# A change to a kernel

A Trainium2 kernel in raw Bass. Each change is traced through the code before it is run; then its result is given, and at the end why.

## The inputs

The reference program's inputs, by name, type and shape:

~~~text
L0_attn_x: float32 [16, 512, 128]
L0_attn_Wq: float32 [128, 128]
L0_attn_bq: float32 [128]
L0_attn_Wk: float32 [128, 128]
L0_attn_bk: float32 [128]
L0_attn_Wv: float32 [128, 128]
L0_attn_bv: float32 [128]
L0_attn_Wo: float32 [128, 128]
L0_attn_bo: float32 [128]
L0_ffn_gate_w: float32 [8, 128]
L0_ffn_w1: float32 [8, 512, 128]
L0_ffn_w2: float32 [8, 128, 512]
L0_ffn_w3: float32 [8, 512, 128]
~~~

## The kernel

This version passes the check below. Parts that the changes do not touch are left out, as marked.

~~~python
from contextlib import ExitStack
import numpy as np
import concourse.bass as bass
from concourse import mybir
P = 128
NB, L, D = 16, 512, 128
NH = 16
DK = D // NH
NT = NB * L
QC = L // P
HG = 4
NG = NH // HG
VW = 32
# ... lines 14 to 26 left out
FIRST = 2 * ROUTED * L // TK - (E - 1)
# ... lines 28 to 34 left out
BIG = 3.0e38
def layer(nc, xT, x, wqT, wkT, wvT, woT, bq, bk, bv, bo, gateT, w1T, w3T, w2T, out):
    f32, bf16, i32 = mybir.dt.float32, mybir.dt.bfloat16, mybir.dt.int32
    ALU, ACT, AXX = mybir.AluOpType, mybir.ActivationFunctionType, mybir.AxisListType.X
    q_parts_d = nc.dram_tensor("q_parts_d", [2, PARTS, DK, NH * L], bf16).ap()
    k_parts_d = nc.dram_tensor("k_parts_d", [2, KPLANES, DK, NH * L], bf16).ap()
# ... lines 41 to 46 left out
    with ctx:
# ... lines 48 to 55 left out
        pt_flat = [sb(f"probs{n}", [P, HG * QC * L]) for n in range(2)]
        PT = [t[:, :].rearrange("p (j c q) -> p j c q", j=HG, c=QC) for t in pt_flat]
        xT_sb = [sb(f"xT{n}", [D, L]) for n in range(2)]
        x_sb = sb("x", [P, QC, D])
        wq_sb, wk_sb, wo_sb = (sb(n, [D, D]) for n in ("wq", "wk", "wo"))
# ... lines 61 to 71 left out
        maxima_sb = [sb(f"{n}_maxima", [P, MB, L], bf16) for n in "qk"]
        QM, KM = ([t[:, n, :] for n in range(MB)] for t in maxima_sb)
        full = [sb(f"full_{n}", [P, L]) for n in "qk"]
        qk_parts = [sb(f"{n}_parts", [P, PARTS, L], bf16) for n in "qk"]
        VE = [sb(f"values{n}", [P, QC, NH, VW]) for n in range(2)]
# ... lines 77 to 81 left out
        TN = sb("TN", [P, NG, L // VW, VW])
        recips = sb("recips", [P, 3, NG * QC * HG])
        T1, T2 = (sb(n, [P, NG, L // VW, DK]) for n in ("T1", "T2"))
        attn = sb("attn", [P, L // VW, NG, DK])
        attnT = sb("attnT", [D, L])
# ... lines 87 to 91 left out
        LL = sb("logits", [P, 2, QC, E])
# ... lines 93 to 97 left out
        H = sb("H", [P, 2, QC, E])
# ... lines 99 to 110 left out
        XE = [sb(f"sent{n}", [P, QC, 2, ROW]) for n in range(2)]
# ... lines 112 to 125 left out
        def psum(name, banks):
            return ctx.enter_context(nc.psum_tensor(name, [P, banks, L], f32))
# ... lines 128 to 132 left out
        RING, YRING = 6, 3
# ... lines 134 to 137 left out
        XGT = [parts_flat[1][:, n * TK:(n + 1) * TK] for n in range(2)]
# ... lines 139 to 144 left out
        HH = [carve(0, at + n * FC * TK, FC * TK).rearrange("p (c q) -> p c q", c=FC) for n in range(2)]
        at += 2 * FC * TK
        YO = [carve(0, at + n * TK, TK).rearrange("p (w d) -> p w d", w=HALVES) for n in range(YRING)]
        W1T, W3T = ([t[:, :] for t in ts] for ts in (xT_sb, full))
        up_ps, lin_ps = (mx_ps[:, 2 * n:2 * n + 2, :].rearrange("p k (c q) -> p (k c) q", q=TK) for n in range(2))
        y_ps = ring_ps[1][:, 0, :]
        def tile_by_expert(first, last):
            words = (last - first) * E
            return [parts_flat[0][0:1, n * words:(n + 1) * words].rearrange("p (t e) -> p t e", e=E) for n in range(2)]
        FRING, RRING, FSTATS = 8, 7, 4
        def carve3(n):
            return carve(1, n * L, L).rearrange("p (c d) -> p c d", c=QC)
        Y0, Y1 = ([carve3(FRING * k + n) for n in range(FRING)] for k in range(2))
        RES = [regions[3][:, n * L:(n + 1) * L].rearrange("p (c d) -> p c d", c=QC) for n in range(RRING)]
        def statistics(at, words):
            first = RRING * L + FSTATS * QC * at
# ... lines 161 to 166 left out
        SUMS_HELD = len(sum_ps)
# ... lines 168 to 175 left out
        s_split, s_split_step = sem("qk_split"), sem("qk_split_step")
        s_first_split, s_first_stored = sem("first_split"), [sem(f"first_{n}_stored") for n in "qk"]
        s_cleared = sem("values_and_rows_cleared")
        s_parts_stored, STORES = [sem(f"{n}_parts_stored") for n in "qk"], (16, 16 * 3)
        s_qk_loaded, UNIT_LOADS = [sem(f"qk_loaded{n}") for n in range(2 * NG)], 16 * 2
        s_maxima_in, MAXIMA_LOADS = [sem(f"maxima_operands_loaded{n}") for n in range(MB)], 16 * 2 * 2
        s_v_step = sem("values_without_key0")
        s_mx_ready, s_mx_done = sem("mx_ready"), sem("mx_done")
        s_m_split, s_m_split_step = sem("m_split"), sem("m_split_step")
        s_m_loaded = [sem(f"m_loaded{n}") for n in range(2)]
        s_ring_ready, s_ring_done = sem("ring_ready"), sem("ring_done")
        s_pv_ready, s_acc_drained = sem("pv_ready"), sem("acc_drained")
        s_norm, s_at = sem("norm_step"), sem("attn_transposed")
        s_xb, s_ysum = sem("x_plus_bo"), sem("residual_sum")
        s_ln, s_rstd = sem("ln_step"), sem("rstd_done")
        s_rt, s_expd, s_offs = sem("route_step"), sem("expd_done"), sem("offsets_step")
        s_sent_step, s_scattered = sem("sent_x"), sem("scattered")
        s_tab, s_tab_done = sem("table_step"), sem("table_done")
        s_ends, s_pad = sem("expert_ends"), sem("padding_stored")
        s_w13, s_w2 = sem("expert_weights_in"), sem("expert_weights_out")
        s_xg = [sem(f"xg_loaded{n}") for n in range(RING)]
        s_xb_in = [sem(f"row_blocks_loaded{n}") for n in range(BRING)]
        s_turned = sem("rows_turned")
        s_up, s_lin, s_silu, s_h = sem("up_ready"), sem("lin_ready"), sem("silu_done"), sem("h_done")
        s_w_copied = sem("tile_weights_copied")
        s_y_ready, s_y = sem("y_ready"), sem("y_drained")
        s_y_out = [sem(f"y_scattered{n}") for n in range(YRING)]
        s_f_in = [sem(f"final_loaded{n}") for n in range(FRING)]
        s_f_step, s_f_rstd, s_f_sum = sem("final_step"), sem("final_rstd"), sem("final_sum")
        s_f_norm = sem("final_norm")
        s_f_stored = [sem(f"final_stored{n}") for n in range(RRING)]
        s_f_vareps = sem("final_vareps")
        UNITS, STEPS = NB * NG, 2 * QC
        PERIODS = range(-2, NB * NG)
        def is_unit(u):
# ... lines 211 to 221 stand in the diff
        for what in BEFORE:
            ring_at[what] = ring_count
            ring_count += 1
        for p in PERIODS:
            for k in range(STEPS):
                if is_unit(p):
                    ring_at["st", p, 2 * k] = ring_count
                    ring_at["st", p, 2 * k + 1] = ring_count + 1
                    ring_count += 2
                if k == 1 and is_unit(p + 1):
                    ring_at["mT", p + 1] = ring_count
                    ring_count += 1
                if (p, k) in ONCE:
                    ring_at[ONCE[p, k]] = ring_count
                    ring_count += 1
                if p > -2 and (p % NG, k) in BEHIND:
                    name, off = BEHIND[p % NG, k]
                    if is_seq(p // NG + off):
                        ring_at[name, p // NG + off] = ring_count
                        ring_count += 1
        TAIL_RING = {(1, 1): ("px", NB - 2), (5, 0): ("wo0", NB - 1), (5, 1): ("wo1", NB - 1),
                     (15, 1): ("px", NB - 1)}
        TAIL = ring_count
# ... lines 245 to 252 stand in the diff
            return s_qk_loaded[u % (2 * NG)], UNIT_LOADS * (u // (2 * NG) + 1)
        def maxima_in(u):
            return s_maxima_in[u % MB], MAXIMA_LOADS * (u // MB + 1)
        def stored(b, which):
            return s_parts_stored[which], STORES[which] * (b + 1)
        def first_stored(which):
            return s_first_stored[which], 16 * (which + 1)
        def score_rows(t, g):
            return t[0:KR, HG * g:HG * (g + 1), :]
        def score_queries(b, g):
            return q_parts_d[b % 2, :, :, HG * g * L:HG * (g + 1) * L].rearrange("t d q -> (t d) q")\
                .unsqueeze(1).to_broadcast([PARTS * DK, PARTS, HG * L])
        def score_keys(b, g):
            first = k_parts_d[b % 2, 1:1 + PARTS, :, HG * g * L:HG * (g + 1) * L]
            return bass.AP(first.tensor, first.offset, [[NH * L, PARTS * DK], [DK * NH * L, PARTS], [1, HG * L]])
        def maxima_rows(t, u, r):
            return t[u % MB][r:P:2, :]
        def maxima_queries(u):
            b, g = divmod(u, NG)
            first = q_parts_d[b % 2, 0:2, :, HG * g * L:HG * (g + 1) * L]
            return bass.AP(first.tensor, first.offset, [[L, HG], [NH * L, 2 * DK], [1, L]])
        def maxima_keys(u, r):
            b, g = divmod(u, NG)
            first = k_parts_d[b % 2, r:r + 2, :, HG * g * L:HG * (g + 1) * L]
            return bass.AP(first.tensor, first.offset, [[L, HG], [NH * L, 2 * DK], [1, L]])
        def split_no(b, which):
            return 2 * (b - 1) + which
        def split_done(b, which):
            return (s_first_split, 8 - which) if b == 0 else (s_split, split_no(b, which) + 1)
        def halves(t):
            return HALVES if t < FULL else 1
        def rows_in(t):
            return s_xg[t % RING], 16 * (t // RING + 1)
        def blocks_in(t):
            return s_xb_in[t % BRING], 16 * (P // VW) * (t // BRING + 1)
# ... lines 288 to 297 left out
        def _(sp):
            def load_xT(b):
                if is_seq(b - 2):
                    sp.wait_ge(s_ring_ready, ring_at["v1", b - 2] + 1)
                sp.dma_start(xT_sb[b % 2][:, :], xT[:, b * L:(b + 1) * L]).then_inc(s_xT[b % 2], 16)
            load_xT(0)
            sp.dma_start(wk_sb[:, :], wkT).then_inc(s_weights_qk, 16)
# ... lines 305 to 312 left out
            def by_head(planes):
                return planes.rearrange("t d (h q) -> (d h) t q", q=L)
            def load_x(b):
                if is_seq(b - 1):
                    sp.wait_ge(s_ysum, b)
                sp.dma_start(x_sb[:, :, :], x_b[b]).then_inc(s_x, 16)
            def store_parts(b, which):
                sp.wait_ge(*split_done(b, which))
                if is_seq(b - 2):
# ... lines 322 to 341 left out
            def load_qk(u):
# ... lines 343 to 346 left out
                if is_unit(u - 2 * NG):
                    sp.wait_ge(s_ring_ready, ring_at["st", u - 2 * NG, 15] + 1)
# ... lines 349 to 360 left out
            def load_weights(u, s_loaded, *weights):
                sp.wait_ge(s_ring_ready, ring_at["st", u, 15] + 1)
                words = slice(E * F // NG * (u % NG), E * F // NG * (u % NG + 1))
# ... lines 364 to 387 left out
            for p in PERIODS[1:]:
# ... lines 389 to 391 left out
                if g == 1 and is_seq(b - 1):
                    load_x(b - 1)
                if g == 1 and is_seq(b + 2):
# ... lines 395 to 468 left out
        def _(pe):
            def ring_bank(*what):
                n = ring_at[what]
                if n >= 3:
                    pe.wait_ge(s_ring_done, n - 2 if n < TAIL else n)
                return bank_of(n)
            def maxima(u, c):
                n = QC * u + c
                if n >= 1:
                    pe.wait_ge(s_mx_done, n)
                if c == 0:
                    pe.wait_ge(*maxima_in(u))
                q, k = QM[u % MB], KM[u % MB]
                for j in range(HG):
                    rows = slice(VW * j, VW * (j + 1))
                    last = nc.tensor.matmul(mx_ps[:, j, :], q[rows, P * c:P * (c + 1)], k[rows, :], start=True, stop=True)
                last.then_inc(s_mx_ready, 1)
            def scores(u, i):
                b, g = divmod(u, NG)
                h, c = HG * g + i // QC, i % QC
                bank = ring_bank("st", u, i)
                if i == 0:
                    pe.wait_ge(*qk_loaded(u))
                    pe.wait_ge(s_m_loaded[u % 2], 16 * MR * (u // 2 + 1))
                nc.tensor.matmul(bank, KS[b % 2][0:KR + MR, h, P * c:P * (c + 1)],
                                 QS[b % 2][0:KR + MR, h, :], start=True, stop=True).then_inc(s_ring_ready, 1)
            def values(u, c):
                b, g = divmod(u, NG)
                if c == 0:
                    if u > 0:
                        pe.wait_ge(s_acc_drained, u)
                    pe.wait_ge(s_v_step, 3 * (b + 1))
                pe.wait_ge(s_ring_done, ring_at["st", u, (HG - 1) * QC + c] + 1)
                for j in range(HG):
                    last = nc.tensor.matmul(acc_ps[VW * j:VW * (j + 1), 0, :], VE[b % 2][:, c, HG * g + j, :],
                                            PT[u % 2][:, j, c, :], start=(c == 0), stop=(c == QC - 1))
                if c == QC - 1:
                    last.then_inc(s_pv_ready, 1)
            def negmax_to_rows(u):
                bank = ring_bank("mT", u)
                pe.wait_ge(s_mx_done, QC * (u + 1))
                nc.tensor.transpose(bank[0:HG * QC, 0:P], rowmax[u % 2][:, :], ident[:, :])\
# ... lines 511 to 523 stand in the diff
                    pe.wait_ge(s_woh, 1)
                    nc.tensor.matmul(bank[:, 0:E], centre[:, :], gate_sb[:, :], start=True, stop=True)
                    nc.tensor.transpose(bank[:, P:2 * P], wog_sb[:, 0:D], ident[:, :])
                    last = nc.tensor.transpose(bank[:, 2 * P:3 * P], bo_sb[:, :], ident[:, :])
                elif name == "gw":
                    pe.wait_ge(s_ring_done, ring_at["gc", b] + 1)
                    for n in range(2):
                        last = nc.tensor.matmul(bank[:, E * n:E * (n + 1)], ysum[:, n, :], wvg_sb[:, D:D + E],
                                                start=True, stop=True)
                elif name in ("v0", "v1"):
                    for i in range(QC // 2):
                        c = QC // 2 * int(name[1:]) + i
                        last = nc.tensor.matmul(bank[:, (D + E) * i:(D + E) * (i + 1)], xT_sb[b % 2][:, P * c:P * (c + 1)],
                                                wvg_sb[:, :], start=True, stop=True)
                elif name in ("wo0", "wo1"):
                    pe.wait_ge(s_at, b + 1)
                    if b == 0:
                        pe.wait_ge(s_ring_done, ring_at["gw", 0] + 1)
                    for i in range(QC // 2):
                        c = QC // 2 * int(name[2:]) + i
                        last = nc.tensor.matmul(bank[:, (D + E) * i:(D + E) * (i + 1)], attnT[:, P * c:P * (c + 1)],
                                                wog_sb[:, :], start=True, stop=True)
                elif name == "px":
                    pe.wait_ge(s_rt, RT * b + 12)
                    nc.tensor.matmul(bank[:, 0:QC * E], upper[:, :], Hs[:, :, :], start=True, stop=True)
                    last = nc.tensor.matmul(bank[:, QC * E:2 * QC * E], ones[:, :], Hs[:, :, :],
                                            start=True, stop=True)
                last.then_inc(s_ring_ready, 1)
            pe.wait_ge(s_pool_const, 1)
            spare = ones[:, :].bitcast(bf16)
            for n in range(WARMING[0]):
                nc.tensor.matmul(acc_ps[:, 0, 0:2 * P], spare[:, 0:P], spare[:, :], start=True, stop=True)
            for what in BEFORE:
                behind(*what)
            for n in range(WARMING[1]):
                nc.tensor.matmul(acc_ps[:, 0, 0:2 * P], spare[:, 0:P], spare[:, :], start=True, stop=True)
            for p in PERIODS:
                b, g = divmod(p, NG)
                for k in range(STEPS):
# ... lines 563 to 582 left out
                    if p > -2 and (g, k) in BEHIND:
                        name, off = BEHIND[g, k]
                        if is_seq(b + off):
                            behind(name, b + off)
            def tile_up(t):
# ... lines 588 to 591 left out
                for c in range(FC):
                    n = P * halves(t)
                    last = nc.tensor.matmul(up_ps[:, c, 0:n], W1T[t % 2][:, P * c:P * (c + 1)], XGT[t % 2][:, 0:n],
                                            start=True, stop=True)
                last.then_inc(s_up, 1)
            def tile_lin(t):
                pe.wait_ge(s_w_copied, 2 * t + 2)
                n = P * halves(t)
                for c in range(FC):
                    if t >= 1 and c % 2 == 0:
                        pe.wait_ge(s_h, 2 * (t - 1) + c // 2 + 1)
                    last = nc.tensor.matmul(lin_ps[:, c, 0:n], W3T[t % 2][:, P * c:P * (c + 1)], XGT[t % 2][:, 0:n],
                                            start=True, stop=True)
                    if c % 2 == 1:
                        last.then_inc(s_lin, 1)
            def tile_down(t):
                if t == 0:
                    pe.wait_ge(s_tab_done, 1)
                    pe.wait_ge(s_ring_done, TAIL)
# ... lines 611 to 617 left out
                for w in range(halves(t)):
                    at = TK * (t % 2) + D * w
                    for c in range(FC):
                        if w == 0 and c % 2 == 0:
                            pe.wait_ge(s_h, 2 * t + c // 2 + 1)
                        last = nc.tensor.matmul(y_ps[:, at:at + D], HH[t % 2][:, c, P * w:P * (w + 1)],
                                                W2[:, bass.ds(expert + c * D, D)], start=(c == 0), stop=(c == FC - 1))
                last.then_inc(s_y_ready, 1)
# ... lines 626 to 640 left out
                beside(t, 1)
            for n in range(IDLE):
                nc.tensor.matmul(acc_ps[:, 0, :], KS[1][:, 0, 0:P], KS[1][:, 0, :], start=True, stop=True)
            pe.wait_ge(s_y, TILES)
            for b in range(NB):
                pe.wait_ge(s_f_in[b % FRING], 16 * 2 * (b // FRING + 1))
                if b >= SUMS_HELD:
                    pe.wait_ge(s_f_norm, b - SUMS_HELD + 1)
                for n, part in enumerate((Y0, Y1)):
                    last = nc.tensor.matmul(sum_ps[b % SUMS_HELD], ident[:, :], part[b % FRING].rearrange("p c d -> p (c d)"),
                                            start=(n == 0), stop=(n == 1))
                last.then_inc(s_f_sum, 1)
        @block.scalar
        def _(act):
            nc.scalar.dma_start(wq_sb[:, :], wqT).then_inc(s_weights_qk, 16)
            for dst, src in ((bq_sb, bq), (bk_sb, bk)):
                nc.scalar.dma_start(dst[:, :], src).then_inc(s_biases_qk, 16)
            act.wait_ge(s_pool_const, 1)
            nc.scalar.activation(warm[:, :], ones[:, 0:1], ACT.Identity).then_inc(s_warm, 1)
            act.wait_ge(s_biases_qk, 16 * 2)
            def ring_bank(*what):
                act.wait_ge(s_ring_ready, ring_at[what] + 1)
                return bank_of(ring_at[what])
            def exp_chunk(u, i):
                if i == 0 and u >= 2:
                    act.wait_ge(s_pv_ready, u - 1)
                nc.scalar.activation(PT[u % 2][:, i // QC, i % QC, :], ring_bank("st", u, i),
                                     ACT.Exp, scale=SCALE).then_inc(s_ring_done, 1)
            def negmax_rows(u):
                if u >= 2:
                    act.wait_ge(s_m_split, u - 1)
                nc.scalar.activation(negmax[u % 2][:, :], ring_bank("mT", u)[0:HG * QC, 0:P], ACT.Copy)\
                  .then_inc(s_ring_done, 1)
            def behind(name, b):
                if name == "gc":
# ... lines 676 to 686 stand in the diff
                    done = nc.scalar.activation(ysum[:, 0:2, :], bank[:, P:3 * P].rearrange("p (n d) -> p n d", n=2), ACT.Copy)
                elif name == "gw":
                    nc.scalar.activation(wog_sb[:, D:D + E], bank[:, 0:E], ACT.Copy)
                    done = nc.scalar.activation(bog_sb[:, :], bank[:, E:2 * E], ACT.Copy)
                elif name in ("v0", "v1"):
                    chunks = slice(QC // 2 * int(name[1:]), QC // 2 * (int(name[1:]) + 1))
                    if b < 2:
                        act.wait_ge(s_cleared, b + 1)
                    if b >= 2:
                        act.wait_ge(s_pv_ready, NG * (b - 1))
                    if b >= 3:
                        act.wait_ge(s_pre, 2 * (b - 2))
                    rows = bank[:, 0:QC // 2 * (D + E)].rearrange("p (c d) -> p c d", c=QC // 2)
                    nc.scalar.activation(xgate[b % 3][:, chunks, :], rows[:, :, D:D + E], ACT.Copy)
                    done = nc.scalar.activation(VE[b % 2][:, chunks, :, DK:2 * DK],
                                                rows[:, :, 0:D].rearrange("p c (h d) -> p c h d", h=NH), ACT.Copy)
                elif name in ("wo0", "wo1"):
                    chunks = slice(QC // 2 * int(name[2:]), QC // 2 * (int(name[2:]) + 1))
                    if b > 0:
                        act.wait_ge(s_ysum, b)
                        act.wait_ge(s_pre, 2 * b)
                    done = nc.scalar.activation(attn_out[:, chunks, :], bank[:, 0:QC // 2 * (D + E)]
                                                .rearrange("p (c d) -> p c d", c=QC // 2), ACT.Copy)
                elif name == "px":
                    done = nc.scalar.activation(prefix[:, :, :, :], bank[:, 0:2 * QC * E]
                                                .rearrange("p (s c e) -> p s c e", s=2, c=QC), ACT.Copy)
                done.then_inc(s_ring_done, 1)
            def magnitudes(b):
                act.wait_ge(s_logits, b + 1)
                if b > 0:
                    act.wait_ge(s_rt, RT * b)
                nc.scalar.activation(mags[:, :, :], LL[:, 0, :, :], ACT.Abs).then_inc(s_mags, 1)
            def routing_exp(b):
                act.wait_ge(s_rt, RT * b + 8)
                nc.scalar.activation(expd[:, :, :, :], dist[:, :, :, :], ACT.Exp, scale=-1.0).then_inc(s_expd, 1)
            def normed_rows(b, c):
                if c == 0:
                    act.wait_ge(s_rstd, 4 * (b + 1))
                nc.scalar.activation(XE[b % 2][:, c, 0, 0:D], ysum[:, c, :], ACT.Identity, scale=rstd[:, c:c + 1],
# ... lines 726 to 735 left out
            for what in BEFORE:
# ... lines 737 to 740 left out
            for p in PERIODS:
                b, g = divmod(p, NG)
                for k in range(STEPS):
# ... lines 744 to 750 left out
                    if p > -2 and (g, k) in BEHIND:
                        name, off = BEHIND[g, k]
                        if is_seq(b + off):
                            behind(name, b + off)
                    if g == 0 and k % 2 == 1 and is_seq(b - 2):
                        normed_rows(b - 2, k // 2)
                    if (g, k) == (0, 2) and is_seq(b - 2):
                        magnitudes(b - 2)
                    if (g, k) == (0, 6) and is_seq(b - 2):
# ... lines 760 to 764 left out
                        copy_weights(0)
            for t in range(TILES):
                if is_tile(t + 1):
                    copy_weights(t + 1)
                if t == 0:
                    magnitudes(NB - 2)
                    routing_exp(NB - 2)
                act.wait_ge(s_up, t + 1)
                if t == 0:
                    act.wait_ge(s_pv_ready, UNITS - 1)
                n = P * halves(t)
                nc.scalar.activation(SG[t % 2][:, :, 0:n], up_ps[:, :, 0:n], ACT.Silu).then_inc(s_silu, 1)
                if t == 10:
                    magnitudes(NB - 1)
                if t in (2, 16):
                    for c in range(QC):
                        normed_rows(NB - 2 if t == 2 else NB - 1, c)
                if t == 13:
                    routing_exp(NB - 1)
                for place in range(2):
                    if (t, place) in TAIL_RING:
                        behind(*TAIL_RING[t, place])
            for b in range(NB):
                act.wait_ge(s_f_rstd, 3 * (b + 1))
                if b >= RRING:
                    act.wait_ge(s_f_stored[b % RRING], 16 * (b // RRING))
                for c in range(QC):
                    last = nc.scalar.activation(RES[b % RRING][:, c, :], sum_ps[b % SUMS_HELD][:, P * c:P * (c + 1)],
                                                ACT.Identity, scale=f_rstd[:, b % FSTATS, c:c + 1],
                                                bias=f_shift[:, b % FSTATS, c:c + 1])
                last.then_inc(s_f_norm, 1)
        @block.vector
        def _(dve):
            V = nc.vector
            two_ones = float(np.array([0x3F803F80], np.uint32).view(np.float32)[0])
# ... lines 800 to 806 stand in the diff
                dve.wait_ge(s_first_split, n + 2)
                V.tensor_copy(parts[:, 1, :], exact[:, :]).then_inc(s_first_split, 1)
            def rest(which):
                exact, parts = full[which], qk_parts[which]
                dve.wait_ge(s_first_split, 6 + (which == 0))
                V.tensor_tensor(parts[:, 2, :], exact[:, :], parts[:, 1, :], ALU.subtract).then_inc(s_first_split, 1)
            lead(0)
            lead(1)
            rest(1)
            rest(0)
            V.memset(regions[3][64:P, :], two_ones).then_inc(s_ones, 1)
            def maxima(u, c):
                n = QC * u + c
                if c == 0 and u >= 2:
                    dve.wait_ge(s_ring_ready, ring_at["mT", u - 2] + 1)
                dve.wait_ge(s_mx_ready, n + 1)
                V.tensor_reduce(rowmax[u % 2][:, :].rearrange("p (j c) -> p j c", c=QC)[:, :, c], mx_ps[:, :, :], axis=AXX,
                                op=ALU.max, negate=True).then_inc(s_mx_done, 1)
            def sums_by_query(u):
                b, g = divmod(u, NG)
                if g == 0 and b > 0:
                    dve.wait_ge(s_norm, NORM * (b - 1) + 7)
                dve.wait_ge(s_pv_ready, u + 1)
                V.transpose(TN[:, g, :, :].rearrange("p c v -> p (c v)"), acc_ps[:, 0, :]).then_inc(s_acc_drained, 1)
            SUMS = TN[:, :, :, :].rearrange("p g c v -> p (g c) v")
            def second_sums(b):
                dve.wait_ge(s_acc_drained, NG * (b + 1))
                dve.wait_ge(s_norm, NORM * b)
                V.scalar_tensor_tensor(out=recips[:, 1, :], in0=SUMS[:, :, 2 * DK], scalar=1e-9, in1=SUMS[:, :, 2 * DK + 1],
                                       op0=ALU.mult, op1=ALU.max).then_inc(s_norm, 1)
            def reciprocals(b):
                dve.wait_ge(s_norm, NORM * b + 2)
                V.reciprocal(recips[:, 0, :], recips[:, 0, :]).then_inc(s_norm, 1)
            def attn_to_rows(b):
                dve.wait_ge(s_norm, NORM * (b + 1))
                if b > 0:
                    dve.wait_ge(s_ring_ready, ring_at["wo1", b - 1] + 1)
# ... lines 844 to 860 left out
            def route(rb, step):
# ... lines 862 to 864 left out
                if step in (0, 6):
# ... lines 866 to 869 left out
                    done = V.tensor_reduce(top[:, s, :], LL[:, s, :, :], axis=AXX, op=ALU.max)
                elif step in (1, 7):
                    rt(step)
                    s = step // 6
                    done = V.scalar_tensor_tensor(out=dist[:, s, :, :], in0=LL[:, s, :, :], scalar=-1.0,
                                                  in1=per_chunk(top[:, s, :]), op0=ALU.mult, op1=ALU.add)
                elif step in (2, 8):
                    rt(step)
                    done = V.scalar_tensor_tensor(out=absl[:, :, :], in0=dist[:, step // 6, :, :], scalar=0.0,
                                                  in1=rev[:, :, :], op0=ALU.is_equal, op1=ALU.mult)
                elif step in (3, 9):
                    rt(step)
                    done = V.tensor_reduce(rank[:, :], absl[:, :, :], axis=AXX, op=ALU.max)
                elif step in (4, 10):
                    rt(step)
                    done = V.tensor_tensor(H1 if step == 4 else H2, absl[:, :, :], per_chunk(rank[:, :]), ALU.is_equal)
                elif step == 5:
                    rt(step)
                    done = V.scalar_tensor_tensor(out=L2, in0=H1, scalar=-BIG, in1=L1, op0=ALU.mult, op1=ALU.add)
                elif step == 11:
                    rt(step)
                    done = V.tensor_tensor(Hs[:, :, :], H1, H2, ALU.add)
                elif step == 12:
                    dve.wait_ge(s_mags, rb + 1)
                    done = V.tensor_tensor(factor[:, :, :, :], per_choice(mags[:, :, :]),
                                           top[:, :, :].unsqueeze(3).to_broadcast([P, 2, QC, E]), ALU.max)
                elif step == 13:
                    rt(step)
                    done = V.scalar_tensor_tensor(out=kept[:, :, :, :], in0=factor[:, :, :, :], scalar=JITTER2,
                                                  in1=dist[:, :, :, :], op0=ALU.mult, op1=ALU.is_ge)
                elif step == 14:
                    rt(step)
                    dve.wait_ge(s_expd, rb + 1)
                    done = V.tensor_tensor(factor[:, :, :, :], kept[:, :, :, :], expd[:, :, :, :], ALU.mult)
                elif step == 15:
                    rt(step)
                    done = V.tensor_reduce(wsum[:, :, :], factor[:, :, :, :], axis=AXX, op=ALU.add)
                elif step == 16:
                    rt(step)
                    if is_seq(rb - 2):
                        dve.wait_ge(s_scattered, SPARE + SENT * (rb - 1))
                    done = V.reciprocal(XE[par][:, :, :, D + 1].rearrange("p c s -> p s c"), wsum[:, :, :])
                elif step == 17:
                    dve.wait_ge(s_offs, OFFS * (rb + 1))
                    done = V.tensor_tensor(place[:, :, :], prefix[:, 0, :, :], offs[:, 0:QC, :], ALU.add)
                elif step == 18:
                    rt(step)
                    done = V.tensor_tensor(factor[:, :, :, :], H[:, :, :, :], per_choice(place[:, :, :]), ALU.mult)
                elif step == 19:
                    rt(step)
                    done = V.tensor_reduce(pos[par][:, :, :], factor[:, :, :, :], axis=AXX, op=ALU.max)
                done.then_inc(s_rt, 1)
# ... lines 922 to 937 left out
            def tile_places(first, last):
                ge, gn = tile_by_expert(first, last)
                which = slice(first, last)
                def by_tile(x):
                    return x.unsqueeze(1).to_broadcast([1, last - first, E])
# ... lines 943 to 945 left out
                tb(V.tensor_tensor(ge, tile_no[:, 0:last - first].unsqueeze(2).to_broadcast([1, last - first, E]),
                                   by_tile(cum), ALU.is_ge))
                tb(V.tensor_reduce(expert[:, which], ge, axis=AXX, op=ALU.add))
            def tile_steps(first, last):
                ge, gn = tile_by_expert(first, last)
                no = tile_step[:, 0:last - first]
                tb(V.tensor_tensor(gn, ge, move.unsqueeze(1).to_broadcast([1, last - first, E]), ALU.mult))
                tb(V.tensor_reduce(no, gn, axis=AXX, op=ALU.add))
            def tile_rows(first, last, rows):
                which = slice(first, last)
                no = tile_step[:, 0:last - first]
                tb(V.tensor_tensor(no, tile_no[:, 0:last - first], no, ALU.add))
                tb(V.tensor_tensor(no, no, start[:, 0:1].to_broadcast([1, last - first]), ALU.add))
# ... lines 959 to 992 left out
            for p in PERIODS:
                b, g = divmod(p, NG)
                for k in range(STEPS):
# ... lines 996 to 999 left out
                    if is_seq(b - 1):
# ... lines 1001 to 1014 left out
                    if is_seq(b - 2) and (g, k) in ROUTE and (p, k) not in LAST_ROUTES:
                        for step in ROUTE[g, k]:
                            route(b - 2, step)
                    if (g, k) == (3, 0) and is_seq(b - 1):
# ... lines 1019 to 1079 left out
            for t in range(TILES + 1):
# ... lines 1081 to 1086 left out
                if is_tile(t - 1):
# ... lines 1088 to 1091 left out
                    for w in range(halves(t - 1)):
                        at = TK * ((t - 1) % 2) + D * w
                        row = XG[(t - 1) % RING][:, w, :]
                        last = V.scalar_tensor_tensor(out=YO[(t - 1) % YRING][:, w, :], in0=y_ps[:, at:at + D],
                                                      scalar=row[:, D + 1:D + 2], in1=row[:, 0:D],
                                                      op0=ALU.mult, op1=ALU.add)
                    last.then_inc(s_y, 1)
                if is_tile(t):
                    dve.wait_ge(s_silu, t + 1)
                    n = P * halves(t)
                    for s in range(2):
                        part = slice(FC // 2 * s, FC // 2 * (s + 1))
# ... lines 1104 to 1122 left out
        def _(pool):
            G = nc.gpsimd
            step_of = [0]
            def cst(ins):
                step_of[0] += 1
                ins.then_inc(s_pool_const, 1)
                pool.wait_ge(s_pool_const, step_of[0])
            cst(G.memset(ones[:, :], 1.0))
            cst(G.affine_select(out=ident[:, :], in_=ones[:, :], compare_op=ALU.is_equal, fill=0.0, base=0,
                                pattern=[[-1, P]], channel_multiplier=1))
            cst(G.affine_select(out=upper[:, :], in_=ones[:, :], compare_op=ALU.is_gt, fill=0.0, base=0,
                                pattern=[[1, P]], channel_multiplier=-1))
            cst(G.tensor_scalar(centre[:, :], ident[:, :], -1.0 / D, 2.0, ALU.add, ALU.mult))
            cst(G.memset(minushalf[:, :], -0.5))
            cst(G.iota(rev[:, :, :], pattern=[[0, QC], [-1, E]], base=E, channel_multiplier=0,
                       allow_small_or_imprecise_dtypes=True))
            cst(G.iota(eoff[:, :], pattern=[[REGION // 64, E]], base=0, channel_multiplier=0,
                       allow_small_or_imprecise_dtypes=True))
            cst(G.tensor_scalar(eoff[:, :], eoff[:, :], 64.0, None, ALU.mult))
            cst(G.iota(partition[:, :], pattern=[[0, 1]], base=0, channel_multiplier=1,
                       allow_small_or_imprecise_dtypes=True))
            cst(G.tensor_scalar(notkey0[:, :], partition[:, :], 0.0, None, ALU.is_gt))
            cst(G.iota(dest[:, :, :], pattern=[[NT, 2], [P, QC]], base=0, channel_multiplier=1,
                       allow_small_or_imprecise_dtypes=True))
            cst(G.iota(tile_no[:, :], pattern=[[1, TILES]], base=0, channel_multiplier=0,
                       allow_small_or_imprecise_dtypes=True))
            cst(G.memset(padrow[:, :], 0.0))
            cst(G.memset(padrow[:, D:D + 1].bitcast(i32), SKIP))
            G.memset(rank[:, :], 0.0).then_inc(s_const, 1)
            def split_negmax(u):
                pool.wait_ge(s_ring_done, ring_at["mT", u] + 1)
                if u >= 2:
                    pool.wait_ge(s_m_loaded[u % 2], 16 * MR * (u // 2))
                G.tensor_copy(negmax_parts[u % 2][:, 0, :], negmax[u % 2][:, :]).then_inc(s_m_split_step, 1)
                pool.wait_ge(s_m_split_step, u + 1)
                G.tensor_tensor(negmax_parts[u % 2][:, 1, :], negmax[u % 2][:, :], negmax_parts[u % 2][:, 0, :],
                                ALU.subtract).then_inc(s_m_split, 1)
# ... lines 1160 to 1166 stand in the diff
                G.tensor_copy(parts[:, 0, :], exact[:, :]).then_inc(s_split_step, 1)
                pool.wait_ge(s_split_step, 3 * n + 1)
                G.tensor_tensor(exact[:, :], exact[:, :], parts[:, 0, :], ALU.subtract).then_inc(s_split_step, 1)
            def split_rest(b, which):
                n = split_no(b, which)
                exact, parts = full[which], qk_parts[which]
                pool.wait_ge(s_split_step, 3 * n + 2)
                G.tensor_copy(parts[:, 1, :], exact[:, :]).then_inc(s_split_step, 1)
                pool.wait_ge(s_split_step, 3 * n + 3)
                G.tensor_tensor(parts[:, 2, :], exact[:, :], parts[:, 1, :], ALU.subtract).then_inc(s_split, 1)
            def values_with_bias(b):
                VEb = VE[b % 2]
                pool.wait_ge(s_ring_done, ring_at["v1", b] + 1)
                if b == 0:
                    pool.wait_ge(s_weights, s_weights_last)
                G.tensor_tensor(VEb[:, :, :, 0:DK], VEb[:, :, :, DK:2 * DK],
                                bv_sb[:, :].rearrange("p (h d) -> p h d", h=NH).unsqueeze(1)
                                           .to_broadcast([P, QC, NH, DK]), ALU.add).then_inc(s_v_step, 1)
            def values_without_key0(b):
                VEb = VE[b % 2]
                pool.wait_ge(s_v_step, 3 * b + 1)
                G.tensor_scalar(VEb[:, 0, :, DK:2 * DK], VEb[:, 0, :, 0:DK], notkey0[:, 0:1], None,
                                ALU.mult).then_inc(s_v_step, 1)
                G.tensor_copy(VEb[:, 1:QC, :, DK:2 * DK], VEb[:, 1:QC, :, 0:DK]).then_inc(s_v_step, 1)
            SUMS = TN[:, :, :, :].rearrange("p g c v -> p (g c) v")
            z = SUMS[:, :, 2 * DK]
            product, second, inverse2 = (recips[:, n, :] for n in range(3))
            def by_head(t):
                return t[:, :, :, :].rearrange("p g c d -> p (g c) d")
            def per_head(n):
                return recips[:, n, :].unsqueeze(2).to_broadcast([P, NG * L // VW, DK])
            def product_of_sums(b):
                pool.wait_ge(s_norm, NORM * b + 1)
                G.tensor_tensor(product, second, z, ALU.mult).then_inc(s_norm, 1)
            def normalise_second(b):
# ... lines 1202 to 1221 left out
            def residual(b):
                pool.wait_ge(s_ring_done, ring_at["wo1", b] + 1)
# ... lines 1224 to 1253 left out
            def finish_sent(b):
# ... lines 1255 to 1260 left out
                G.tensor_scalar(dest[:, :, :], dest[:, :, :], float(L), None, ALU.add).then_inc(s_sent_step, 1)
            def count_rows(b):
                pool.wait_ge(s_ring_done, ring_at["px", b] + 1)
# ... lines 1264 to 1286 left out
                cst(G.tensor_scalar(VE[n][:, 0, :, 2 * DK + 1], VE[n][:, 0, :, 2 * DK + 1], notkey0[:, 0:1],
                                    None, ALU.mult))
                G.memset(XE[n][:, :, :, :], 0.0).then_inc(s_cleared, 1)
            def beside_reduction(p, w):
                if is_unit(p + 2):
                    pool.wait_ge(s_mx_ready, QC * (p + 2) + w + 1)
            def chunk(n):
                return n // QC, range(n % QC, n % QC + 1)
            def scatter_chunk(b, n):
                if is_seq(b):
                    scatter(b, *chunk(n))
            pool.wait_ge(*split_done(0, 0))
            clear(0)
            clear(1)
            values_with_bias(0)
            values_without_key0(0)
            split_lead(1, 0)
            split_rest(1, 0)
            beside_reduction(-1, 1)
            split_negmax(0)
            split_lead(1, 1)
            split_rest(1, 1)
            for p in PERIODS[2:]:
                b, g = divmod(p, NG)
                if p == 2:
                    store_spare_rows()
                if g == 0:
                    beside_reduction(p, 0)
                    if is_seq(b + 2):
                        split_lead(b + 2, 0)
                    beside_reduction(p, 1)
                    if is_unit(p + 1):
                        split_negmax(p + 1)
                    scatter_chunk(b - 3, 0)
                    beside_reduction(p, 2)
                    if is_seq(b + 2):
                        split_rest(b + 2, 0)
                    beside_reduction(p, 3)
                    if is_seq(b + 2):
                        split_lead(b + 2, 1)
                    scatter_chunk(b - 3, 1)
                elif g == 1:
                    beside_reduction(p, 0)
                    if is_seq(b - 2):
                        finish_sent(b - 2)
                    scatter_chunk(b - 3, 2)
                    beside_reduction(p, 1)
                    if is_unit(p + 1):
                        split_negmax(p + 1)
                    if is_seq(b - 1):
                        product_of_sums(b - 1)
                    scatter_chunk(b - 3, 3)
                    beside_reduction(p, 2)
                    if is_seq(b - 1):
                        normalise_second(b - 1)
                    beside_reduction(p, 3)
                    if is_seq(b - 1):
                        normalise_first(b - 1)
                    scatter_chunk(b - 3, 4)
                elif g == 2:
                    beside_reduction(p, 0)
                    if is_seq(b - 1):
                        normalised_sum(b - 1)
                    scatter_chunk(b - 3, 5)
                    beside_reduction(p, 1)
                    if is_unit(p + 1):
                        split_negmax(p + 1)
                    if is_seq(b - 2):
                        count_rows(b - 2)
                    beside_reduction(p, 2)
                    if is_seq(b + 2):
                        split_rest(b + 2, 1)
                    scatter_chunk(b - 3, 6)
                    beside_reduction(p, 3)
                    if is_seq(b - 1):
                        add_bo(b - 1)
                    scatter_chunk(b - 3, 7)
                else:
                    beside_reduction(p, 0)
                    if is_seq(b - 1):
                        residual(b - 1)
# ... lines 1368 to 1370 left out
                    if is_seq(b + 1):
                        values_with_bias(b + 1)
                    beside_reduction(p, 2)
                    if is_seq(b + 1):
                        values_without_key0(b + 1)
                    beside_reduction(p, 3)
                    if is_seq(b - 1):
# ... lines 1378 to 1428 left out
def kernel(**inputs):
# ... lines 1430 to 1452 left out
    return r.results[0]["out"].reshape(NB, L, D)
~~~

## The check

Each version is built for the chip and then run in the instruction-level simulator with its race detector on. The run must end, and the outputs must be finite and agree with the reference within bounds. A version can fail by a data race, a semaphore race, a deadlock, NaN or inf, wrong values, a read of memory that it has not written, or a refusal by the build. The simulator fills memory that was never written with NaN and refuses most reads of bytes that still belong to an earlier tile.

## Change 1, to the kernel above

~~~diff
--- before.py
+++ after.py
@@ -211,11 +211,11 @@
             return 0 <= u < UNITS
         def is_seq(b):
             return 0 <= b < NB
-        BEHIND = {(0, 3): ("k1", 2), (1, 3): ("v0", 1), (1, 5): ("v1", 1), (1, 7): ("px", -2),
-                  (2, 5): ("wo0", -1), (2, 7): ("wo1", -1), (3, 3): ("q0", 3), (3, 5): ("q1", 3), (3, 7): ("k0", 3)}
-        BEFORE = (("q0", 0), ("q1", 0), ("k0", 0), ("k1", 0))
+        BEHIND = {(0, 3): ("k1", 2), (0, 5): ("k2", 2), (1, 3): ("v0", 1), (1, 5): ("v1", 1), (1, 7): ("px", -2),
+                  (2, 3): ("q0", 3), (2, 5): ("wo0", -1), (2, 7): ("wo1", -1), (3, 3): ("q1", 3), (3, 5): ("q2", 3), (3, 7): ("k0", 3)}
+        BEFORE = (("q0", 0), ("q1", 0), ("q2", 0), ("k0", 0), ("k1", 0), ("k2", 0))
         ONCE = {(-2, 1): ("gc", 0), (-2, 2): ("gw", 0), (-2, 3): ("v0", 0), (-2, 4): ("v1", 0), (-2, 5): ("q0", 1),
-                (-2, 6): ("q1", 1), (-2, 7): ("k0", 1), (-1, 0): ("k1", 1)}
+                (-2, 6): ("q1", 1), (-2, 7): ("q2", 1), (-1, 0): ("k0", 1), (-1, 2): ("k1", 1), (-1, 3): ("k2", 1)}
         ROUTE = {(0, 0): range(0, 3), (0, 2): range(3, 6), (0, 4): range(6, 9), (1, 0): range(9, 10), (1, 4): range(10, 13),
                  (2, 0): range(13, 16), (2, 4): range(16, 19), (3, 0): range(19, 20)}
         ring_at, ring_count = {}, 0
@@ -245,8 +245,9 @@
         for what in TAIL_RING.values():
             ring_at[what] = ring_count
             ring_count += 1
-        def half(name):
-            return slice(L // 2 * int(name[1]), L // 2 * (int(name[1]) + 1))
+        def third(name):
+            edges = (0, 176, 344, L)
+            return slice(edges[int(name[1])], edges[int(name[1]) + 1])
         def bank_of(n):
             return ring_ps[n % 3 if n < TAIL else 2][:, 0, :]
         def qk_loaded(u):
@@ -511,13 +512,13 @@
                   .then_inc(s_ring_ready, 1)
             def behind(name, b):
                 bank = ring_bank(name, b)
-                if name in ("q0", "q1", "k0", "k1"):
+                if name in ("q0", "q1", "q2", "k0", "k1", "k2"):
                     if name == "q0":
                         pe.wait_ge(s_xT[b % 2], 16 * (b // 2 + 1))
                         if b == 0:
                             pe.wait_ge(s_weights_qk, s_weights_qk_last)
-                    last = nc.tensor.matmul(bank[:, 0:L // 2], (wq_sb if name[0] == "q" else wk_sb)[:, :],
-                                            xT_sb[b % 2][:, half(name)], start=True, stop=True)
+                    last = nc.tensor.matmul(bank[:, third(name)], (wq_sb if name[0] == "q" else wk_sb)[:, :],
+                                            xT_sb[b % 2][:, third(name)], start=True, stop=True)
                 elif name == "gc":
                     pe.wait_ge(s_weights, s_weights_last)
                     pe.wait_ge(s_const, 1)
@@ -676,11 +677,11 @@
                     act.wait_ge(s_weights, s_weights_last)
                     nc.scalar.activation(wog_sb[:, 0:D], wo_sb[:, :], ACT.Copy, scale=0.5).then_inc(s_woh, 1)
                 bank = ring_bank(name, b)
-                if name in ("q0", "q1", "k0", "k1"):
+                if name in ("q0", "q1", "q2", "k0", "k1", "k2"):
                     which = int(name[0] == "k")
                     if b > 0:
                         act.wait_ge(*split_done(b - 1, which))
-                    done = nc.scalar.activation(full[which][:, half(name)], bank[:, 0:L // 2], ACT.Identity,
+                    done = nc.scalar.activation(full[which][:, third(name)], bank[:, third(name)], ACT.Identity,
                                                 bias=(bq_sb, bk_sb)[which][:, 0:1])
                 elif name == "gc":
                     nc.scalar.activation(wvg_sb[:, D:D + E], bank[:, 0:E], ACT.Copy)
@@ -800,7 +801,7 @@
             V.memset(regions[2][64:P, :], two_ones).then_inc(s_ones, 1)
             def lead(which):
                 exact, parts, n = full[which], qk_parts[which], 3 * which
-                dve.wait_ge(s_ring_done, ring_at[("q1", "k1")[which], 0] + 1)
+                dve.wait_ge(s_ring_done, ring_at[("q2", "k2")[which], 0] + 1)
                 V.tensor_copy(parts[:, 0, :], exact[:, :]).then_inc(s_first_split, 1)
                 dve.wait_ge(s_first_split, n + 1)
                 V.tensor_tensor(exact[:, :], exact[:, :], parts[:, 0, :], ALU.subtract).then_inc(s_first_split, 1)
@@ -1160,7 +1161,7 @@
             def split_lead(b, which):
                 n = split_no(b, which)
                 exact, parts = full[which], qk_parts[which]
-                pool.wait_ge(s_ring_done, ring_at[("q1", "k1")[which], b] + 1)
+                pool.wait_ge(s_ring_done, ring_at[("q2", "k2")[which], b] + 1)
                 pool.wait_ge(*stored(b - 1, which))
                 if b == 1:
                     pool.wait_ge(*first_stored(which))
~~~

### Trace

1. The diff, in its order.
- Hunk 1: `BEHIND`, `BEFORE` and `ONCE` go from two to three Q and K projections per sequence. `("q0", 3)` moves from key `(3, 3)` to `(2, 3)`, `q1` to `(3, 3)`, `q2` takes `(3, 5)`, `k0` stays at `(3, 7)`, `k1` at `(0, 3)`, and `k2` takes `(0, 5)`. This renumbers `ring_at` for `s_ring_ready` and `s_ring_done`.
- Hunk 2: `half` becomes `third`, with edges 0, 176, 344, 512.
- Hunk 3: the tensor engine writes `bank[:, third(name)]` of a ring PSUM bank from `xT_sb[b % 2]`.
- Hunk 4: the scalar engine drains the same columns into `full[which]`.
- Hunks 5 and 6: `lead` and `split_lead` wait for `q2`/`k2` instead of `q1`/`k1`.

2. Columns. The thirds are 0:176, 176:344 and 344:512, with widths 176, 168 and 168, which sum to 512. The output starts at fp32 column 0, 176 or 344 of one 2 KiB bank and ends at 512 at most, so no matmul leaves its bank. The moving width is below 512. The drain reads `bank[:, third(name)]`, the columns just written. With all three pieces run, `full` is completely covered.

3. Ring protocol. Is each new piece counted on both sides? `behind` on the tensor engine ends in `last.then_inc(s_ring_ready, 1)`, and on the scalar engine in `done.then_inc(s_ring_done, 1)`. Before reuse, `pe.wait_ge(s_ring_done, n - 2 ...)` holds ring entry n until entry n-3 is drained, with banks n % 3. For `BEFORE` the entries are 0 to 5: k0 is entry 3 in bank 0 and waits for 1, which is the drain of q0. That bank is safe under any renumbering, as long as engine order equals `ring_at` order. Part of both engine loops is left out, but the printed `BEHIND` branches use the same test.

4. Start-up splits. `lead(0)` waits for `ring_at["q2", 0] + 1` = 3, and `lead(1)` for `ring_at["k2", 0] + 1` = 6. Each covers all three drains of its tensor, because the scalar engine drains in ring order with one increment per drain. This closes for sequence 0.

5. Sequence 1 through `ONCE`. The keys are (-2,5) q0, (-2,6) q1, (-2,7) q2, (-1,0) k0, (-1,2) k1 and (-1,3) k2. All six pieces are present. Key (-1,3) also meets `BEHIND[(3, 3)]`, since divmod(-1, 4) = (-1, 3). The ring numbering puts `ONCE` before `BEHIND`, so k2 of sequence 1 comes before q1 of sequence 2. On the pool, `split_lead(1, 0)` waits for q2 and `split_lead(1, 1)` for k2.

6. A middle trip, b = 4 (p = 16 to 19). Entries are k1 of 6 at (0,3), k2 of 6 at (0,5), q0 of 7 at (2,3), q1 of 7 at (3,3), q2 of 7 at (3,5) and k0 of 7 at (3,7). Can q0 of 7 overwrite `full[0]` before the split of 6 ends? The scalar engine waits for `split_done(6, 0)`, that is `s_split` >= 11. The pool runs `split_rest(b + 2, 0)` in g = 0, ahead of g = 2, so the wait is met and protects the buffer. For k0 of 7 the wait is 12, which `split_rest(6, 1)` provides in g = 2, before (3,7). `split_lead(6, 1)` in g = 0 now waits for k2 at (0,5). The printed code shows no tensor work before (0,5) that needs the pool instruction behind it.

7. The xT operand on that trip. q0 of 7 reads `xT_sb[1]` after `pe.wait_ge(s_xT[b % 2], 16 * (b // 2 + 1))` = 64. `load_xT(7)` waits for v1 of 5, at (1,5), which precedes (2,3). Its place in the SP loop is left out, so a longer stall cannot be measured. Only the `q0` branch holds this wait; q1 and q2 depend on q0 standing before them in the tensor queue.

8. First trips, with that dependence in mind: where does q0 of sequence 2 stand? `("q0", 3)` yields sequence 2 when b = -1, and g = 2 with b = -1 is p = -2. The numbering has `if p > -2 and (p % NG, k) in BEHIND`, and both engines have `if p > -2 and (g, k) in BEHIND`. The guard is false at p = -2. `ONCE` holds only `("q0", 1)`, and `BEFORE` only `("q0", 0)`. At p = 2 (b = 0, g = 2) the entry is already q0 of 3. So q0 of 2 is never numbered, issued or drained. Since all three loops skip it alike, the ring counts still agree and no KeyError or hang arises from printed lines. In the old table `(3, 3)` reached sequence 2 at p = -1, which the guard admits.

9. Consequence for the load. At p = -1, k = 3 the tensor engine issues q1 of 2: `xT_sb[0][:, 176:344]`. The DMA of `load_xT(2)` writes `xT_sb[0]` and increments `s_xT[0]` to 32. SP waits only for v1 of 0 to be ready before starting it. The wait for 32 sat in the missing q0 of 2. Can another wait stand in? `ring_bank` waits on `s_ring_done`, and the printed scalar branch waits on `s_ring_ready` and `split_done(1, 0)`, which trace to older ring entries and the pool, none of them to this DMA. Issue of a DMA is not its landing: the Trainium skill's DMA page says the full semaphore increment is what shows the data has landed. So the write of `xT_sb[0]` and the reads by q1 of 2 and q2 of 2 are unordered.

10. Consequence for values. `full[0][:, 0:176]` keeps the sequence 1 residual left by `ALU.subtract`. `split_lead(2, 0)` waits for q2 of 2 and splits all 512 columns, so Q of sequence 2 is wrong in 176 queries. Those words are finite and written, so neither NaN nor an unwritten read follows from them.

11. The last trip. q0 of 15 comes at b = 12, p = 50, and k2 of 15 at b = 13, p = 52. For b = 13, `is_seq(16)` is false. Nothing else is dropped at the end.

12. Weighing. Bank use, column legality and the split waits hold. The moved `q0` entry falls in the excluded period -2, which removes one projection and with it the only wait on the second load of `xT_sb[0]`. The missing order exists on every schedule and is met at p = -1, long before an output can be compared. Wrong values for sequence 2 are certain too, but are found only at the end. The forecast is a data race between the load of xT for sequence 2 and the q1 matmul.

Verdict before the run: it fails with a data race (chance of passing: 3 in 100).

### Result

The version failed with a data race.

~~~text
RaceCondition: Single-core race (core 0)
READ(xT0_sb) without proper synchronization with prior op WRITE(xT0_sb) that updates xT_loaded0 to 32, but this READ only waited on xT_loaded0 >= 16. The prior op is SDMA packets on HWDGE queue of SP (qSPDynamicHW) engines 0,1,2,3,4,5,6,7,8,9,10,11,12,13,14,15 (#32 on engine 0).
Prior Instruction I-96 :  SP DMACopy wait:S[ring_ready]>=10 out=[dt.float32@xT0_sb_set:[[512, 128], [1, 512]]] in=[dt.float32@xT_set+1024:[[8192, 128], [1, 512]]] queue=qSPDynamicHW mode=Copy oob_is_err=True cce_op=AluOpType.bypass single_packet=False ant_dge_precooked=True  update:S[xT_loaded0]+=16
Current Instruction I-4055 :  PE Matmult wait:S[ring_done]>=15 out=[dt.float32@ring_ps2_set+176:[[512, 128], [1, 168]]] in=[dt.float32@xT0_sb_set+176:[[512, 128], [1, 168]], dt.float32@wq_sb_set:[[128, 128], [1, 128]]] start_tensor_calc=True stop_tensor_calc=True tile_size=(128, 128) tile_position=(0, 0)  update:S[ring_ready]++1
~~~

## Trying a fix

Step 8 found the missing projection and step 9 its race: I-4055 is q1 of sequence 2, holding only xT_loaded0 >= 16, while I-96 raises it to 32. Key (2, 3) falls in the excluded period -2. A repair that leaves this wait to the `q0` branch alone must issue q0 of sequence 2 before its q1; (3, 2) does so through the common table.

~~~diff
--- before.py
+++ after.py
@@ -213,5 +213,5 @@
             return 0 <= b < NB
         BEHIND = {(0, 3): ("k1", 2), (0, 5): ("k2", 2), (1, 3): ("v0", 1), (1, 5): ("v1", 1), (1, 7): ("px", -2),
-                  (2, 3): ("q0", 3), (2, 5): ("wo0", -1), (2, 7): ("wo1", -1), (3, 3): ("q1", 3), (3, 5): ("q2", 3), (3, 7): ("k0", 3)}
+                  (2, 5): ("wo0", -1), (2, 7): ("wo1", -1), (3, 2): ("q0", 3), (3, 3): ("q1", 3), (3, 5): ("q2", 3), (3, 7): ("k0", 3)}
         BEFORE = (("q0", 0), ("q1", 0), ("q2", 0), ("k0", 0), ("k1", 0), ("k2", 0))
         ONCE = {(-2, 1): ("gc", 0), (-2, 2): ("gw", 0), (-2, 3): ("v0", 0), (-2, 4): ("v1", 0), (-2, 5): ("q0", 1),
~~~

At p = -1, key (3, 2) now numbers and issues q0 of sequence 2, with its wait for 32, before q1. Its drain waits for `s_split` >= 1, which the pool gives without k1 or k2 of sequence 1. Later trips have the load and split ready earlier. No count of entries differs except the restored one. Left-out loop order or a stall hidden by the first race remains a modest risk. Chance of passing: 85 in 100.

The patched version passed the check.

The run confirms that key `(3, 2)` restores both the q0 projection of sequence 2 and its wait; the patched version was not run on a chip. It is a cure, and one line suffices. What it gives up is the change's early q0 slot: q0 and q1 now stand in neighbouring steps. A new `ONCE` entry before q1 would be another place. The forecast's remark on left-out loop order rests on unprinted lines.

## Why change 1 failed

The rule is that a piece placed by `BEHIND` exists only from p = -1 on, so an entry with offset 3 has to reach sequence 2 in a g = 3 slot or be listed in `ONCE`. Before the change, `(3, 3): ("q0", 3)` met that rule, and q0 stood in the tensor queue before every other reader of that load.

A chip would be harmed. The Trainium skill's DMA page says data has landed only at the full increment, so stale words are possible. Independently, the missing projection makes 176 query columns of sequence 2 wrong on every schedule; the run stopped before any comparison.

The trace in hindsight. The forecast was right. Step 8 decided it by evaluating `("q0", 3)` at b = -1 against the guard, and step 9 followed it to the missing wait. The recount of steps 3, 5, 6, 7 and 11 holds. Step 9 named q1 and q2; k0, k1 and k2 of sequence 2 lack a wait of their own as well. The result settles its doubt whether another wait stands in: none does. Step 10's second fault goes with the first, since the patched version issues q0 of sequence 2. Steps 3 and 7 leaned on partly unprinted loops, and said so.

To carry over. When an entry of a software-pipelined schedule table moves to another slot, evaluate its first trip against the prologue guard and hand-written start-up list, and check which semaphore wait lived only in the dropped piece.
